# A change to a kernel

A Trainium2 kernel in Tile for eight cores. Each change is traced through the code before it is run; then its result is given, and at the end why.

## The inputs

From the reference program:

~~~python
kernel_name = 'mk_xattn_ffn_d1_seqx_r4_4917d7'
~~~

The reference program's inputs, by name, type and shape, before any split over the cores:

~~~text
x: bfloat16 [16, 256, 256]
ctx_768: bfloat16 [16, 256, 192]
L0_xattn_w_q: bfloat16 [256, 1024]
L0_xattn_w_k: bfloat16 [192, 1024]
L0_xattn_w_v: bfloat16 [192, 1024]
L0_xattn_w_o: bfloat16 [1024, 256]
L0_xattn_b_o: bfloat16 [256]
L0_ffn_router_w: bfloat16 [256, 8]
L0_ffn_router_b: bfloat16 [8]
L0_ffn_w1: bfloat16 [8, 256, 1024]
L0_ffn_b1: bfloat16 [8, 1024]
L0_ffn_w2: bfloat16 [8, 1024, 256]
L0_ffn_b2: bfloat16 [8, 256]
~~~

## The kernel

This version passes the check below.

~~~python
import concourse.bass as bass
from concourse import mybir
from concourse.alu_op_type import AluOpType as A
from concourse.bass import IndirectOffsetOnAxis
AF = mybir.ActivationFunctionType
AX = mybir.AxisListType
BF = mybir.dt.bfloat16
F32 = mybir.dt.float32
U32 = mybir.dt.uint32
CORES = ("core_a", "core_b", "hbm")
NT = 4
NSL = 5
ROW = 136
EPS = 1e-5
BIG = 65536.0
EXT = 272
CR = 1.5 * 2.0 ** 30
def input_shard_spec():
    return {
        "x": (CORES, None, None),
        "ctx_768": (CORES, None, None),
        "L0_ffn_w1": (CORES, None, None),
        "L0_ffn_b1": (CORES, None),
        "L0_ffn_w2": (CORES, None, None),
        "L0_ffn_b2": (CORES, None),
    }
def kernel(tc, ins, outs):
    nc = tc.nc
    out = outs[0]
    V, S, P, T = nc.vector, nc.scalar, nc.gpsimd, nc.tensor
    with (
        tc.sbuf_pool(name="const", bufs=1) as cp,
        tc.sbuf_pool(name="work", bufs=2) as wp,
        tc.sbuf_pool(name="prob", bufs=4) as pp,
        tc.psum_pool(name="ps_s", bufs=2) as ps_s,
        tc.psum_pool(name="ps_o", bufs=1) as ps_o,
        tc.psum_pool(name="ps_m", bufs=2) as ps_m,
        tc.tile_pool(name="dram", bufs=1, space=bass.MemoryType.DRAM) as dp,
    ):
        pid = V.partition_id()
        def load(eng, name, shape, src, dt=BF):
            t = cp.tile(shape, dt, name=name)
            eng.dma_start(out=t[:], in_=src)
            return t
        x_src = ins["x"].rearrange("b (t p) d -> p b t d", p=128)
        c_src = ins["ctx_768"].rearrange("b (t p) d -> p b t d", p=128)
        wk_src = ins["L0_xattn_w_k"].rearrange("(k p) n -> p k n", p=96)
        wv_src = ins["L0_xattn_w_v"].rearrange("(k p) n -> p k n", p=96)
        wq_src = ins["L0_xattn_w_q"].rearrange("(k p) n -> p k n", p=128)
        xt = [cp.tile([128, 2, 256], BF, name=f"xt{b}") for b in range(2)]
        ctx = [cp.tile([128, 2, 192], BF, name=f"ctx{b}") for b in range(2)]
        wk, wv, wq = [], [], []
        nc.sync.dma_start(out=xt[0][:], in_=x_src[:, 0])
        nc.scalar.dma_start(out=ctx[0][:], in_=c_src[:, 0])
        sl = [slice(h * 512, (h + 1) * 512) for h in range(2)]
        wk.append(load(nc.sync, "wk0", [96, 2, 512], wk_src[:, :, sl[0]]))
        wv.append(load(nc.scalar, "wv0", [96, 2, 512], wv_src[:, :, sl[0]]))
        wq.append(load(nc.sync, "wq0", [128, 2, 512], wq_src[:, :, sl[0]]))
        nc.sync.dma_start(out=xt[1][:], in_=x_src[:, 1])
        wv.append(load(nc.sync, "wv1", [96, 2, 512], wv_src[:, :, sl[1]]))
        nc.sync.dma_start(out=ctx[1][:], in_=c_src[:, 1])
        wk.append(load(nc.sync, "wk1", [96, 2, 512], wk_src[:, :, sl[1]]))
        wq.append(load(nc.sync, "wq1", [128, 2, 512], wq_src[:, :, sl[1]]))
        S.preload_act_table_set("natural_log_exp_and_others")
        epst = cp.tile([128, 1], F32, name="epst")
        V.memset(epst[:], EPS)
        mhalf = cp.tile([128, 1], F32, name="mhalf")
        P.memset(mhalf[:], -0.5)
        onesb = cp.tile([128, 128], BF, name="onesb")
        V.memset(onesb[:], 1.0)
        ident = cp.tile([128, 128], BF, name="ident")
        P.affine_select(out=ident[:], in_=onesb[:], pattern=[[-1, 128]], compare_op=A.is_equal,
                        fill=0.0, base=0, channel_multiplier=1)
        bo = load(nc.sync, "bo", [128, 256], ins["L0_xattn_b_o"][None, :].broadcast_to([128, 256]))
        rw = cp.tile([128, 2, 9], BF, name="rw")
        P.memset(rw[:, :, 8:9], 1.0)
        nc.sync.dma_start(out=rw[:, :, 0:8], in_=ins["L0_ffn_router_w"].rearrange("(k p) n -> p k n", p=128))
        boc = load(nc.sync, "boc", [128, 2], ins["L0_xattn_b_o"].rearrange("(k p) -> p k", p=128))
        rb = load(nc.sync, "rb", [128, 8], ins["L0_ffn_router_b"][None, :].broadcast_to([128, 8]))
        wo = cp.tile([128, 8, EXT], BF, name="wo")
        nc.sync.dma_start(out=wo[:, :, 0:256], in_=ins["L0_xattn_w_o"].rearrange("(k p) n -> p k n", p=128))
        bocb = cp.tile([128, 2, 128], BF, name="bocb")
        P.tensor_copy(bocb[:], boc[:, :, None].broadcast_to([128, 2, 128]))
        b1 = load(nc.sync, "b1", [128, 8], ins["L0_ffn_b1"].rearrange("o (m p) -> p (o m)", p=128))
        b2 = load(nc.sync, "b2", [1, 256], ins["L0_ffn_b2"][:, :])
        w1 = load(nc.sync, "w1", [128, 2, 1024], ins["L0_ffn_w1"].rearrange("o (k p) n -> p (o k) n", p=128))
        w2 = load(nc.sync, "w2", [128, 8, 256], ins["L0_ffn_w2"].rearrange("o (k p) n -> p (o k) n", p=128))
        def konst(name, shape, dt, pattern, base, cm):
            t = cp.tile(shape, dt, name=name)
            P.iota(t[:], pattern=pattern, base=base, channel_multiplier=cm, allow_small_or_imprecise_dtypes=True)
            return t
        mones = cp.tile([128, 128], BF, name="mones")
        P.memset(mones[:], -1.0)
        ntri = cp.tile([128, 128], BF, name="ntri")
        P.affine_select(out=ntri[:], in_=mones[:], pattern=[[-1, 128]], compare_op=A.is_gt,
                        fill=0.0, base=0, channel_multiplier=1)
        P.affine_select(out=ntri[:], in_=ntri[:], pattern=[[-1, 128]], compare_op=A.not_equal,
                        fill=-BIG, base=0, channel_multiplier=1)
        iota1 = konst("iota1", [128, 128, 8], BF, [[1, 128], [0, 8]], 1, 0)
        iotac = konst("iotac", [128, NSL], F32, [[128, NSL]], int(CR), 0)
        kinds = cp.tile([128, 32, 2], F32, name="kinds")
        for b in range(2):
            P.iota(kinds[:].rearrange("p (r b j) k -> p r b j k", b=2, j=2)[:, :, b, :, 0], pattern=[[256, 8], [128, 2]],
                   base=b * 2048 - 8192, channel_multiplier=0, allow_small_or_imprecise_dtypes=True)
        P.iota(kinds[:, :, 1], pattern=[[0, 32]], base=0, channel_multiplier=1, allow_small_or_imprecise_dtypes=True)
        ones32 = cp.tile([128, 32], F32, name="ones32")
        P.memset(ones32[:], 1.0)
        xs = cp.tile([128, NSL, ROW], F32, name="xs")
        P.memset(xs[:], 0.0)
        Yb = dp.tile([4096, 256], BF, name="Yb")
        b1f = cp.tile([128, 8], F32, name="b1f")
        P.tensor_copy(b1f[:], b1[:])
        xb = cp.tile([128, NT, EXT], F32, name="xb")
        def late():
            P.memset(xb[:, :, 264:EXT], 0.0)
            for b in range(2):
                P.tensor_tensor(xb[:, 2 * b:2 * b + 2, 0:256], xt[b][:], bo[:, None, :].broadcast_to([128, 2, 256]), A.add)
        def late_zero():
            zero = cp.tile([128, 2048], BF, name="zero")
            P.memset(zero[:], 0.0)
            for i in range(4):
                nc.gpsimd.dma_start(out=Yb[i * 1024:(i + 1) * 1024, :].rearrange("(p f) d -> p (f d)", p=128), in_=zero[:])
        rs1 = []
        def ln_stats(src, js, nm):
            n = len(js)
            st = cp.tile([128, n, 6], F32, name="st" + nm)
            mv = cp.tile([128, n, 2], F32, name="mv" + nm)
            for i, j in enumerate(js):
                V.bn_stats(st[:, i, :], src[:, j, 0:256])
            for i, j in enumerate(js):
                V.bn_aggr(mv[:, i, :], st[:, i, :])
            rs = cp.tile([128, n], F32, name="rs" + nm)
            if nm in ("x0", "r1"):
                lv = cp.tile([128, n], F32, name="lv" + nm)
                S.activation(lv[:], mv[:, :, 1], AF.Ln, bias=epst[:])
                S.activation(rs[:], lv[:], AF.Exp, scale=-0.5)
            else:
                P.tensor_tensor(rs[:], mv[:, :, 1], epst[:].broadcast_to([128, n]), A.add)
                last = P.tensor_tensor(rs[:], rs[:], mhalf[:].broadcast_to([128, n]), A.pow)
                if nm == "x1":
                    rs1.append(last.ins)
            return mv, rs
        cT = [cp.tile([96, 2, 256], BF, name=f"cT{b}") for b in range(2)]
        xT = [cp.tile([128, 2, 256], BF, name=f"xT{b}") for b in range(2)]
        def ctx_T(b):
            pc = ps_m.tile([128, 2, 256], BF, name="pc", tag="m")
            for k in range(2):
                for j in range(2):
                    T.transpose(pc[0:96, k, j * 128:(j + 1) * 128], ctx[b][:, j, k * 96:(k + 1) * 96], ident[:])
            (S.copy if b == 0 else V.tensor_copy)(cT[b][:], pc[0:96])
        def norm_x(b, st):
            mv, rs = st
            xh = cp.tile([128, 2, 256], BF, name=f"xh{b}")
            for j in range(2):
                V.tensor_scalar(xh[:, j, :], xt[b][:, j, :], mv[:, j, 0:1], rs[:, j:j + 1], A.subtract, A.mult)
            return xh
        def x_T(b, xh):
            pc = ps_m.tile([128, 2, 256], BF, name="pc", tag="m")
            for k in range(2):
                for j in range(2):
                    T.transpose(pc[:, k, j * 128:(j + 1) * 128], xh[:, j, k * 128:(k + 1) * 128], ident[:])
            V.tensor_copy(xT[b][:], pc[:])
        vv = cp.tile([128, NT, 1024], BF, name="vv")
        aT = cp.tile([128, 8, 512], BF, name="aT")
        ls = cp.tile([128, 16, 256], F32, name="ls")
        def warm(n):
            ps = ps_s.tile([128, 2, 2, 256], F32, name="ps", tag="s")
            for _ in range(n):
                T.matmul(ps[:, 0, 0, 0:128], onesb[:], onesb[:], start=True, stop=True)
        def proj0(w, inT, nm):
            pk = ps_s.tile([128, 2, 2, 256], F32, name="p0" + nm, tag="s")
            ts = []
            for hp in range(2):
                for k in range(2):
                    T.matmul(pk[:, hp, 0, :], w[0][:, k, hp * 128:(hp + 1) * 128], inT[:, k, :], start=(k == 0), stop=(k == 1))
            for hp in range(2):
                t = cp.tile([128, 256], BF, name=f"{nm}{hp}")
                (V.tensor_copy if nm == "q0" and hp == 0 else S.copy)(t[:], pk[:, hp, 0, :])
                ts.append(t[:])
            return ts
        def proj_qk(b, hp):
            h, c = hp // 4, slice((hp % 4) * 128, (hp % 4 + 1) * 128)
            pk = ps_m.tile([128, 2, 256], F32, name="pk", tag="m")
            for k in range(2):
                T.matmul(pk[:, 0, :], wk[h][:, k, c], cT[b][:, k, :], start=(k == 0), stop=(k == 1))
            for k in range(2):
                T.matmul(pk[:, 1, :], wq[h][:, k, c], xT[b][:, k, :], start=(k == 0), stop=(k == 1))
            kq = pp.tile([128, 2, 256], BF, name="kq")
            V.tensor_copy(kq[:], pk[:])
            return kq[:, 0, :], kq[:, 1, :]
        def proj_v(j, h):
            pv = ps_o.tile([128, 512], F32, name="pv", tag="o0")
            t = slice((j % 2) * 128, (j % 2 + 1) * 128)
            for k in range(2):
                T.matmul(pv[:], cT[j // 2][:, k, t], wv[h][:, k, :], start=(k == 0), stop=(k == 1))
            return lambda eng: eng(vv[:, j, h * 512:(h + 1) * 512], pv[:])
        def scores(kq):
            ps = ps_s.tile([128, 2, 2, 256], F32, name="ps", tag="s")
            for kt in range(2):
                for h in range(2):
                    r = slice(h * 64, (h + 1) * 64)
                    T.matmul(ps[:, h, kt, :], kq[0][r, kt * 128:(kt + 1) * 128], kq[1][r, :], start=True, stop=True)
            pT = pp.tile([128, 2, 2, 256], BF, name="pT")
            S.activation(pT[:].rearrange("p a b c -> p (a b c)"), ps[:].rearrange("p a b c -> p (a b c)"), AF.Exp, scale=0.125)
            return pT
        def attnv(s, pTs):
            b, hp0 = divmod(2 * s, 8)
            su = ps_o.tile([128, 2, 256], F32, name="su", tag="o0")
            av = ps_o.tile([128, 2, 256], F32, name="av", tag="o1")
            for i in range(2):
                for kt in range(2):
                    for h in range(2):
                        T.matmul(su[h * 64:(h + 1) * 64, i, :], onesb[:, 0:64], pTs[i][:, h, kt, :],
                                 start=(kt == 0), stop=(kt == 1))
            for i in range(2):
                for kt in range(2):
                    for h in range(2):
                        c = (2 * (hp0 + i) + h) * 64
                        T.matmul(av[h * 64:(h + 1) * 64, i, :], vv[:, 2 * b + kt, c:c + 64], pTs[i][:, h, kt, :],
                                 start=(kt == 0), stop=(kt == 1))
            l = ls[:, 2 * s:2 * s + 2, :]
            S.activation(l, su[:], AF.Ln)
            rc = wp.tile([128, 2, 256], F32, name="rc")
            S.activation(rc[:], l, AF.Exp, scale=-1.0)
            return lambda: V.tensor_tensor(aT[:, hp0:hp0 + 2, b * 256:(b + 1) * 256], av[:], rc[:], A.mult)
        x2 = cp.tile([128, NT, EXT], F32, name="x2")
        hx = cp.tile([128, NT, ROW], F32, name="hx")
        csn = cp.tile([128, 8], F32, name="csn")
        woT = cp.tile([128, 2, 1024], BF, name="woT")
        def wo_T(k):
            pc = ps_m.tile([128, 1024], BF, name="pc", tag="m")
            for hp in range(8):
                T.transpose(pc[:, hp * 128:(hp + 1) * 128], wo[:, hp, k * 128:(k + 1) * 128], ident[:])
            V.tensor_copy(woT[:, k, :], pc[:])
        def xraw_T(b):
            pc = ps_m.tile([128, 2, 256], BF, name="pc", tag="m")
            for k in range(2):
                for j in range(2):
                    T.transpose(pc[:, k, j * 128:(j + 1) * 128], xt[b][:, j, k * 128:(k + 1) * 128], ident[:])
            xr = cp.tile([128, 2, 256], BF, name=f"xr{b}")
            S.copy(xr[:], pc[:])
            return xr
        def router_weights(xrs):
            pb = ps_m.tile([128, 13, 9], F32, name="pb", tag="m")
            for hp in range(8):
                for k in range(2):
                    T.matmul(pb[:, hp, :], woT[:, k, hp * 128:(hp + 1) * 128], rw[:, k, :], start=(k == 0), stop=(k == 1))
            for k in range(2):
                T.matmul(pb[:, 8, :], onesb[:], rw[:, k, :], start=(k == 0), stop=(k == 1))
            for j in range(NT):
                for k in range(2):
                    T.matmul(pb[:, 9 + j, :], xrs[j // 2][:, k, (j % 2) * 128:(j % 2 + 1) * 128], rw[:, k, :], start=(k == 0), stop=False)
                for k in range(2):
                    T.matmul(pb[:, 9 + j, :], bocb[:, k, :], rw[:, k, :], start=False, stop=(k == 1))
            G = cp.tile([128, 13, 9], F32, name="G")
            V.tensor_copy(G[:], pb[:])
            P.tensor_scalar(csn[:], G[:, 8, 0:8], -1.0 / 256, None, A.mult)
            w8 = cp.tile([128, 13, 8], F32, name="w8")
            P.tensor_tensor(w8[:], G[:, :, 8:9].broadcast_to([128, 13, 8]), csn[:, None, :].broadcast_to([128, 13, 8]), A.mult)
            P.tensor_tensor(w8[:], w8[:], G[:, :, 0:8], A.add)
            P.tensor_copy(wo[:, :, 256:264], w8[:, 0:8, :])
            P.tensor_tensor(wo[:, :, 264:272], w8[:, 0:8, :], wo[:, :, 256:264], A.subtract)
            P.tensor_copy(xb[:, :, 256:264], w8[:, 9:13, :])
        def w_o(j, hps=range(8), pw=None):
            if pw is None:
                pw = ps_m.tile([128, EXT], F32, name="pw", tag="m")
            for hp in hps:
                T.matmul(pw[:], aT[:, hp, j * 128:(j + 1) * 128], wo[:, hp, :], start=(hp == 0), stop=(hp == 7))
            if hps[-1] == 7:
                V.tensor_tensor(x2[:, j, :], pw[:], xb[:, j, :], A.add)
            return pw
        sel = cp.tile([128, 8, NT], BF, name="sel")
        lgs = {}
        def select(b):
            js = (2 * b, 2 * b + 1)
            mv, rs = ln_stats(x2, js, f"r{b}")
            lg = cp.tile([128, 2, 8], F32, name=f"lg{b}")
            mx = cp.tile([128, 2, 8], F32, name=f"mx{b}")
            V.tensor_tensor(lg[:], x2[:, 2 * b:2 * b + 2, 256:264], x2[:, 2 * b:2 * b + 2, 264:272], A.add)
            for i in range(2):
                V.scalar_tensor_tensor(lg[:, i, :], lg[:, i, :], rs[:, i:i + 1], rb[:], A.mult, A.add)
            for i in range(2):
                V.max(mx[:, i, :], lg[:, i, :])
            V.tensor_tensor(sel[:, :, 2 * b:2 * b + 2].rearrange("p e j -> p j e"), lg[:], mx[:, :, 1:2].broadcast_to([128, 2, 8]), A.is_ge)
            lgs[b] = mv, rs, lg, mx
        def gates(b):
            mv, rs, lg, mx = lgs[b]
            dl = cp.tile([128, 2, 8], F32, name=f"dl{b}")
            V.tensor_tensor(dl[:], lg[:], mx[:, :, 0:1].broadcast_to([128, 2, 8]), A.subtract)
            ex = cp.tile([128, 2, 8], F32, name=f"ex{b}")
            last_exp = S.activation(ex[:], dl[:], AF.Exp)
            for i in range(2):
                (V if b else P).tensor_scalar(hx[:, 2 * b + i, 0:128].bitcast(BF), x2[:, 2 * b + i, 0:256], mv[:, i, 0:1], rs[:, i:i + 1], A.subtract, A.mult)
            sm = cp.tile([128, 2], F32, name=f"sm{b}")
            V.reduce_sum(sm[:], ex[:], axis=AX.X)
            rc4 = cp.tile([128, 2], F32, name=f"rc4{b}")
            V.reciprocal(rc4[:], sm[:])
            for i in range(2):
                V.tensor_scalar(hx[:, 2 * b + i, 128:136], ex[:, i, :], rc4[:, i:i + 1], None, A.mult)
            return last_exp
        X = dp.tile([4096, ROW], F32, name="X")
        M = cp.tile([128, 8, NT], BF, name="M")
        Yr = [cp.tile([128, 8, 2, 256], BF, name=f"Yr{b}") for b in range(2)]
        fin = [cp.tile([128, 2, 256], BF, name=f"fin{b}") for b in range(2)]
        every = [cp.tile([128, 8, 2, 256], BF, name=f"every{b}") for b in range(2)]
        shared = [t[:] for t in (M, X, *Yr, *every)]
        with tc.collective(replica_groups=[list(range(8))], shared_outs=shared, sems=8) as cc:
            def dispatch(b):
                n = cc.remote_dma_broadcast_einops(X[b * 2048:(b + 1) * 2048, :], hx[:, 2 * b:2 * b + 2, :], remote_sem=cc.sems[2 + b],
                                                   repeat="R p j f -> S (R j p) f")
                cc.wait_inc(cc.sems[2 + b], n, acquire=[X[:]])
            vjobs = [(1, 0), (0, 1), (1, 1), (2, 0), (3, 0), (2, 1), (3, 1), ()]
            ET = mybir.EngineType
            with tc.manual_schedule(engines={ET.PE, ET.Activation, ET.DVE}):
                warm(20)
                xh = norm_x(0, ln_stats(xt[0], range(2), "x0"))
                ctx_T(0)
                warm(6)
                x_T(0, xh)
                k0 = proj0(wk, cT[0], "k0")
                kqs = list(zip(k0, proj0(wq, xT[0], "q0")))
                proj_v(0, 0)(V.tensor_copy)
                pTs, xrs, pws, mult = {}, [], None, {}
                for s in range(8):
                    pTs[s] = [scores(kq) for kq in kqs]
                    if s > 1:
                        mult[s - 2]()
                    if vjobs[s]:
                        proj_v(*vjobs[s])(V.tensor_copy)
                    if s < 7:
                        b, hp = divmod(2 * s + 2, 8)
                        kqs = [proj_qk(b, hp), proj_qk(b, hp + 1)]
                    if s > 0:
                        mult[s - 1] = attnv(s - 1, pTs[s - 1])
                    if s == 0:
                        st = ln_stats(xt[1], range(2), "x1")
                    if s == 1:
                        ctx_T(1)
                        xh = norm_x(1, st)
                    if s == 2:
                        x_T(1, xh)
                    if s == 3:
                        with tc.issue_after(rs1[0]):
                            late()
                            late_zero()
                    if s in (3, 4):
                        wo_T(s - 3)
                        xrs.append(xraw_T(s - 3))
                    if s == 5:
                        router_weights(xrs)
                    if s == 6:
                        w_o(0)
                        w_o(1)
                    if s == 7:
                        select(0)
                        pws = [w_o(j, range(4)) for j in (2, 3)]
                        mult[6]()
                mult[7] = attnv(7, pTs[7])
                for j in (2, 3):
                    w_o(j, range(4, 6), pws[j - 2])
                mult[7]()
                for j in (2, 3):
                    w_o(j, range(6, 8), pws[j - 2])
                gates(0)
                select(1)
                n = cc.remote_dma_broadcast_einops(M[:], sel[:], remote_sem=cc.sems[0], rearrange="R p S j -> S p R j")
                cc.wait_inc(cc.sems[0], n, acquire=[M[:]])
                dispatch(0)
                last_exp = gates(1)
                dispatch(1)
            with tc.issue_after(last_exp.ins):
                S.preload_act_table(AF.Gelu)
            pp1 = ps_o.tile([128, 2, 32], F32, name="pp1", tag="o0")
            T.matmul(pp1[:, 1, :], onesb[:], M[:], start=True, stop=True)
            T.matmul(pp1[:, 0, :], ntri[:], M[:], start=True, stop=True)
            sc = cp.tile([128, 32], F32, name="sc")
            V.tensor_tensor_scan(sc[:], ones32[:], pp1[:, 1], 0.0, A.mult, A.add)
            w = cp.tile([128, 32], F32, name="w")
            V.tensor_tensor(w[:], sc[:], pp1[:, 0], A.add)
            t = cp.tile([128, 32], F32, name="t")
            V.tensor_scalar(t[:], w[:], BIG - 64.5, CR, A.add, A.add)
            t2 = cp.tile([128, 32], F32, name="t2")
            V.tensor_scalar(t2[:], t[:], CR, BIG, A.subtract, A.subtract)
            bb = cp.tile([128, 32], BF, name="bb")
            V.tensor_tensor(bb[:], w[:], t2[:], A.subtract)
            oha = cp.tile([128, 32, NSL], F32, name="oha")
            V.tensor_tensor(oha[:], t[:, :, None].broadcast_to([128, 32, NSL]), iotac[:, None, :].broadcast_to([128, 32, NSL]), A.is_equal)
            rhs = cp.tile([128, 32, 2, NSL], BF, name="rhs")
            for k in range(2):
                P.tensor_tensor(rhs[:, :, k, :], oha[:], kinds[:, :, k:k + 1].broadcast_to([128, 32, NSL]), A.mult)
            pi = ps_o.tile([128, 2, NSL], F32, name="pi", tag="o1")
            for q in range(4):
                ohb = cp.tile([128, 128, 8], BF, name=f"ohb{q}")
                V.tensor_tensor(ohb[:], iota1[:], bb[:, None, 8 * q:8 * q + 8].broadcast_to([128, 128, 8]), A.is_equal)
                for g in range(8):
                    T.matmul(pi[:], ohb[:, :, g], rhs[:, 8 * q + g], start=(q + g == 0), stop=(q + g == 10))
            r5 = cp.tile([128, 2, NSL], F32, name="r5")
            V.tensor_copy(r5[:], pi[:])
            idx = cp.tile([128, NSL], U32, name="idx")
            V.scalar_tensor_tensor(idx[:], r5[:, 0, :], 8192.0, r5[:, 1, :], A.add, A.add)
            for a in range(NSL):
                P.indirect_dma_start(out=xs[:, a, :], out_offset=None, in_=X[:, :],
                                     in_offset=IndirectOffsetOnAxis(ap=idx[:, a:a + 1], axis=0),
                                     bounds_check=4095, oob_is_err=False)
            xsT = cp.tile([128, 2, 640], BF, name="xsT")
            gate = cp.tile([128, NSL, 1], F32, name="gate")
            for a in range(NSL):
                pc = ps_m.tile([128, 2, 128], BF, name="pcs", tag="m")
                for k in range(2):
                    T.transpose(pc[:, k, :], xs[:, a, k * 64:(k + 1) * 64].bitcast(BF), ident[:])
                V.tensor_copy(xsT[:, :, a * 128:(a + 1) * 128], pc[:])
                V.tensor_copy(gate[:, a, :], xs[:, a, bass.ds(pid + 128, 1)])
            hT = cp.tile([128, 8, 640], BF, name="hT")
            ys = cp.tile([128, NSL, 256], BF, name="ys")
            for lo_, hi_ in ((0, 256), (256, 640)):
                for m in range(8):
                    ph = ps_s.tile([128, 512], F32, name="ph", tag="s")
                    for k in range(2):
                        T.matmul(ph[:, 0:hi_ - lo_], w1[:, k, m * 128:(m + 1) * 128], xsT[:, k, lo_:hi_], start=(k == 0), stop=(k == 1))
                    S.activation(hT[:, m, lo_:hi_], ph[:, 0:hi_ - lo_], AF.Gelu, bias=b1f[:, m:m + 1])
                for a in range(lo_ // 128, hi_ // 128):
                    py = ps_o.tile([128, 256], F32, name="py", tag=f"o{a % 2}")
                    T.matmul(py[:], onesb[0:1, :], b2[:], start=True, stop=False)
                    for m in range(8):
                        T.matmul(py[:], hT[:, m, a * 128:(a + 1) * 128], w2[:, m, :], start=False, stop=(m == 7))
                    V.tensor_scalar(ys[:, a, :], py[:], gate[:, a, :], None, A.mult)
                    st = P.indirect_dma_start(out=Yb[:, :], out_offset=IndirectOffsetOnAxis(ap=idx[:, a:a + 1], axis=0),
                                              in_=ys[:, a, :], in_offset=None, bounds_check=4095, oob_is_err=False)
                    if a > 0:
                        tc.declare_no_dep(st.ins, group="scatter", reason="the scatters write different rows")
                    tc.add_to_no_dep_group("scatter", st.ins)
            ns = [cc.remote_dma_broadcast_einops(Yr[b][:], Yb[b * 2048:(b + 1) * 2048, :], remote_sem=cc.sems[4 + b],
                                                 rearrange="R (S j p) f -> S p R j f", sizes={"j": 2, "p": 128}) for b in range(2)]
            for b in range(2):
                cc.wait_inc(cc.sems[4 + b], ns[b], acquire=[Yr[b][:]])
                pf = ps_m.tile([128, 512], F32, name="pf", tag="m")
                for r in range(8):
                    T.matmul(pf[:], ident[:], Yr[b][:, r].rearrange("p a b -> p (a b)"), start=(r == 0), stop=(r == 7))
                V.tensor_tensor(fin[b][:], pf[:].rearrange("p (a b) -> p a b", a=2), x2[:, 2 * b:2 * b + 2, 0:256], A.add)
                n = cc.remote_dma_broadcast_einops(every[b][:], fin[b][:], remote_sem=cc.sems[6 + b], repeat="R p j f -> S p R j f")
                cc.wait_inc(cc.sems[6 + b], n, acquire=[every[b][:]])
                for j in range(2):
                    (nc.sync if j == 0 else nc.scalar).dma_start(
                        out=out[:, :, :].rearrange("(r b) (j p) f -> b j p r f", b=2, p=128)[b, j], in_=every[b][:, :, j, :])
~~~

## The check

Each version is built for the chip and then run in the instruction-level simulator with its race detector on. The run must end, and the outputs must be finite and agree with the reference within bounds. A version can fail by a data race, a semaphore race, a deadlock, NaN or inf, wrong values, a read of memory that it has not written, or a refusal by the build. The simulator fills memory that was never written with NaN and refuses most reads of bytes that still belong to an earlier tile. Tile gives a tile its slot at its first write; tiles of one tag take their slots in the order in which the code first writes them, while other ready work may be reordered; a deadlock over slots is found when the kernel is built. The race detector takes semaphore waits and drains, with what follows from them, as order. Queue order serves between TensorE's matmuls and transposes, except in the row-tile case below; on another engine it does not order a compute instruction's write after an earlier compute instruction's read, whatever the distance. It also counts as data races, when nothing orders them, two engines on one PSUM bank and 32-partition quadrant, reads included; two matmuls from different row tiles of one tiling mode into one bank and quadrant; and two Pool instructions in which different Q7 cores both read or both write the same 16 partitions, the cores being counted from each operand's start partition. A wait on an engine's compute instruction covers its earlier compute instructions. Most reads of SBUF or PSUM bytes last written under another tensor's name are refused, padding included.

## Change 1, to the kernel above

~~~diff
--- before.py
+++ after.py
@@ -13,6 +13,7 @@
 ROW = 136
 EPS = 1e-5
 BIG = 65536.0
+LIMIT = 1e15
 EXT = 272
 CR = 1.5 * 2.0 ** 30
 def input_shard_spec():
@@ -194,14 +195,16 @@
             for k in range(2):
                 T.matmul(pv[:], cT[j // 2][:, k, t], wv[h][:, k, :], start=(k == 0), stop=(k == 1))
             return lambda eng: eng(vv[:, j, h * 512:(h + 1) * 512], pv[:])
-        def scores(kq):
+        acc = cp.tile([128, 2, 12], F32, name="acc")
+        def scores(i, kq):
             ps = ps_s.tile([128, 2, 2, 256], F32, name="ps", tag="s")
             for kt in range(2):
                 for h in range(2):
                     r = slice(h * 64, (h + 1) * 64)
                     T.matmul(ps[:, h, kt, :], kq[0][r, kt * 128:(kt + 1) * 128], kq[1][r, :], start=True, stop=True)
             pT = pp.tile([128, 2, 2, 256], BF, name="pT")
-            S.activation(pT[:].rearrange("p a b c -> p (a b c)"), ps[:].rearrange("p a b c -> p (a b c)"), AF.Exp, scale=0.125)
+            S.activation(pT[:].rearrange("p a b c -> p (a b c)"), ps[:].rearrange("p a b c -> p (a b c)"), AF.Exp, scale=0.125,
+                         accum_out=acc[:, i // 8, i % 8:i % 8 + 1])
             return pT
         def attnv(s, pTs):
             b, hp0 = divmod(2 * s, 8)
@@ -221,8 +224,47 @@
             l = ls[:, 2 * s:2 * s + 2, :]
             S.activation(l, su[:], AF.Ln)
             rc = wp.tile([128, 2, 256], F32, name="rc")
-            S.activation(rc[:], l, AF.Exp, scale=-1.0)
+            S.activation(rc[:], l, AF.Exp, scale=-1.0, accum_out=acc[:, b, 8 + s % 4:9 + s % 4])
             return lambda: V.tensor_tensor(aT[:, hp0:hp0 + 2, b * 256:(b + 1) * 256], av[:], rc[:], A.mult)
+        def unsafe(b):
+            ok = cp.tile([128, 12], BF, name=f"ok{b}")
+            V.tensor_scalar(ok[:], acc[:, b, :], LIMIT, None, A.is_lt)
+            pk = ps_m.tile([128, 12], F32, name="pk", tag="m")
+            T.matmul(pk[0:1, :], onesb[:, 0:1], ok[:], start=True, stop=True)
+            cnt = cp.tile([1, 1], mybir.dt.int32, name=f"cnt{b}")
+            cf = cp.tile([1, 1], F32, name=f"cf{b}")
+            V.reduce_sum(cf[:], pk[0:1, :], axis=AX.X)
+            V.tensor_copy(cnt[:], cf[:])
+            return nc.values_load(cnt[0:1, 0:1], min_val=0, max_val=128 * 12) != 128 * 12
+        def safe_attention(b):
+            for hp in range(8):
+                kq = proj_qk(b, hp)
+                for h in range(2):
+                    r = slice(h * 64, (h + 1) * 64)
+                    ps = ps_s.tile([128, 2, 256], F32, name="pss", tag="s")
+                    for qt in range(2):
+                        T.matmul(ps[:, qt, :], kq[1][r, qt * 128:(qt + 1) * 128], kq[0][r, :], start=True, stop=True)
+                    nm = wp.tile([128, 2], F32, name="nm")
+                    V.reduce_max(nm[:], ps[:], axis=AX.X)
+                    V.tensor_scalar(nm[:], nm[:], -0.125, None, A.mult)
+                    p = wp.tile([128, 2, 256], BF, name="psafe")
+                    sm = wp.tile([128, 2], F32, name="smsafe")
+                    for qt in range(2):
+                        S.activation(p[:, qt, :], ps[:, qt, :], AF.Exp, scale=0.125, bias=nm[:, qt:qt + 1], accum_out=sm[:, qt:qt + 1])
+                    V.reciprocal(sm[:], sm[:])
+                    for qt in range(2):
+                        V.tensor_scalar(p[:, qt, :], p[:, qt, :], sm[:, qt:qt + 1], None, A.mult)
+                    pt = ps_o.tile([128, 2, 256], BF, name="ptsafe", tag="o0")
+                    for kt in range(2):
+                        for qt in range(2):
+                            T.transpose(pt[:, kt, qt * 128:(qt + 1) * 128], p[:, qt, kt * 128:(kt + 1) * 128], ident[:])
+                    pts = wp.tile([128, 2, 256], BF, name="ptss")
+                    V.tensor_copy(pts[:], pt[:])
+                    av = ps_o.tile([128, 256], F32, name="avsafe", tag="o1")
+                    for kt in range(2):
+                        c = (2 * hp + h) * 64
+                        T.matmul(av[r, :], vv[:, 2 * b + kt, c:c + 64], pts[:, kt, :], start=(kt == 0), stop=(kt == 1))
+                    V.tensor_copy(aT[r, hp, b * 256:(b + 1) * 256], av[r, :])
         x2 = cp.tile([128, NT, EXT], F32, name="x2")
         hx = cp.tile([128, NT, ROW], F32, name="hx")
         csn = cp.tile([128, 8], F32, name="csn")
@@ -322,7 +364,7 @@
                 proj_v(0, 0)(V.tensor_copy)
                 pTs, xrs, pws, mult = {}, [], None, {}
                 for s in range(8):
-                    pTs[s] = [scores(kq) for kq in kqs]
+                    pTs[s] = [scores(2 * s + i, kq) for i, kq in enumerate(kqs)]
                     if s > 1:
                         mult[s - 2]()
                     if vjobs[s]:
@@ -349,6 +391,8 @@
                     if s == 5:
                         router_weights(xrs)
                     if s == 6:
+                        with tc.If(unsafe(0), preferred_fallthrough_block=False):
+                            safe_attention(0)
                         w_o(0)
                         w_o(1)
                     if s == 7:
@@ -363,6 +407,11 @@
                     w_o(j, range(6, 8), pws[j - 2])
                 gates(0)
                 select(1)
+                with tc.If(unsafe(1), preferred_fallthrough_block=False):
+                    safe_attention(1)
+                    for j in (2, 3):
+                        w_o(j)
+                    select(1)
                 n = cc.remote_dma_broadcast_einops(M[:], sel[:], remote_sem=cc.sems[0], rearrange="R p S j -> S p R j")
                 cc.wait_inc(cc.sems[0], n, acquire=[M[:]])
                 dispatch(0)
~~~

### Trace

1. The hunks, in order.
 - A constant `LIMIT = 1e15`.
 - `acc` is a new [128, 2, 12] F32 tile. `scores` takes an index `i` and adds `accum_out` into column `i % 8` of row `i // 8`.
 - `attnv` adds an `accum_out` on its Exp, into column `8 + s % 4` of row `b`.
 - `unsafe(b)` is new: tiles `ok`, `cnt`, `cf`, a PSUM tile `pk` on tag "m", and a register load.
 - `safe_attention(b)` is new: `kq` from pool `pp`; PSUM `pss` on tag "s", `ptsafe` on "o0", `avsafe` on "o1"; `wp` tiles `nm`, `psafe`, `smsafe`, `ptss`. It writes `aT`.
 - The call to `scores` passes `2 * s + i`.
 - At `s == 6` an `If` holding `safe_attention(0)` precedes `w_o(0)`.
 - After the first `select(1)`, a second `If` holds `safe_attention(1)`, `w_o(2)`, `w_o(3)` and another `select(1)`.

2. Is every column of `acc` written before `unsafe` reads it? `scores` at s = 0 gives i = 0, 1, so row 0 columns 0, 1; s = 3 gives i = 6, 7, row 0 columns 6, 7; s = 4 gives i = 8, 9, row 1 columns 0, 1; s = 7 gives i = 14, 15, row 1 columns 6, 7. `attnv(s)` has `b = 2 * s // 8`: s = 0..3 fill row 0 columns 8..11, and s = 4..7 fill row 1 columns 8..11. `unsafe(0)` is called at s = 6, after `attnv(5)`. `unsafe(1)` comes after `attnv(7)`. Each row's 12 columns are complete.

3. Is the count right? `ok` is 1.0 for each value below `LIMIT`. `T.matmul(pk[0:1, :], onesb[:, 0:1], ok[:], ...)` sums 128 partitions, and `reduce_sum` adds 12 columns: 128 * 12 = 1536, exact in F32. With ordinary inputs the condition is false. `tensor_copy` converts to int32 in SBUF. The VectorE operands are legal: one PSUM input in the reduction. Nothing fails in the arithmetic.

4. What is the PSUM budget? `ps_s` has 2 buffers of [128, 2, 2, 256] F32, 4096 bytes each, so 4 banks. `ps_o` has `bufs=1` with tags "o0" and "o1", 2 banks. `ps_m` has 2 buffers, 2 banks. All 8 banks are taken, and each "o" tag has exactly one slot. `pss` is 2048 bytes, `ptsafe` 1024 and `avsafe` 1024, so the sizes fit the existing slots. Occupancy then decides.

5. Who holds "o1" at the first `If`? The loop is run by hand.
 - s = 1: `mult[0] = attnv(0, ...)` writes `av` for step 0 into "o1"; its reader is the returned lambda, `V.tensor_tensor(aT[...], av[:], rc[:], A.mult)`, which is not yet emitted.
 - s = 2: `mult[s - 2]()` is `mult[0]()`, emitting that read; then `attnv(1)` takes "o1".
 - s = 5: `mult[3]()`, then `attnv(4)` takes "o1".
 - s = 6: `mult[4]()`, then `mult[5] = attnv(5, pTs[5])` takes "o1". `mult[5]()` is emitted only at s = 7, by `if s > 1: mult[s - 2]()`.
 So when the body of `if s == 6:` is traced, the `av` of step 5 is written and its reader lies in the future.

6. Does `safe_attention(0)` need that slot? Its first trip, hp = 0, h = 0, has `av = ps_o.tile([128, 256], F32, name="avsafe", tag="o1")` and then `T.matmul(av[r, :], ...)`. Its first write needs the sole "o1" slot. The slot is free only when the earlier tile's last accessor, `mult[5]`, is done. `mult[5]` is a VectorE instruction emitted after the whole `If`.

7. Could other ready work be moved to break this? The region is `tc.manual_schedule(engines={ET.PE, ET.Activation, ET.DVE})`, which by its name and engine list keeps these three in code order. The `If` is one discrete unit whose inside cannot be interleaved with instructions outside, so `mult[5]` cannot run in the middle. Could `mult[5]` be hoisted before the `If`? In code order the DVE has the `If` body's `reduce_max`, `tensor_copy(aT[r, hp, ...], av[r, :])` and the rest first. `avsafe`'s matmul waits for `mult[5]`, and `mult[5]` stands behind the DVE instructions of the body, the last of which wait for `avsafe`. That closes a cycle.

8. Does it matter that the branch is not taken on this data? Slots are assigned when the kernel is built, and both paths are built. The allocation inside the body must be satisfied regardless of the condition. The cycle is therefore met at build time.

9. The "o0" slot at the same place: `su` of `attnv(5)` is read by `S.activation(l, su[:], AF.Ln)`, already emitted, so `ptsafe` can follow. Tag "s": the scores of s = 6 were already read by their Exp, so `pss` has free slots. Pool `pp`, `kq`: the two tiles for s = 7 are live, made at s = 6 by `kqs = [proj_qk(b, hp), proj_qk(b, hp + 1)]`; two of the four slots stay free for `safe_attention`. These close.

10. Second `If`: `mult[7]()` is emitted before it, so "o1" is free, and `pws` is finished by `w_o(j, range(6, 8), ...)`. The second `select(1)`, however, makes new tiles `lg1`, `mx1`, `mvr1`, `rsr1` in `cp` with one buffer, and `lgs[b] = mv, rs, lg, mx` replaces the Python record. `gates(1)` then reads those new tiles, written only inside the untaken branch; the bytes were last written under the first tiles. That looks like a refused read at run time, but it lies after the build.

11. The printed lines do not show how `tc.If` behaves inside `manual_schedule`, nor `values_load`.

12. Ranking: the "o1" cycle at s = 6 is certain in code order and found at the build, before the stale read in `gates(1)` can occur in the simulator. The forecast is a deadlock over the PSUM slot "o1", with the refused read of step 10 as the next fault.

Verdict before the run: it deadlocks (chance of passing: 5 in 100).

### Result

The version deadlocked.

~~~text
concourse.bass_interp.DeadlockException: Deadlock detected!
Tile kq_784 (needed by I-778, BassTileConditionalBlock from kernel.py::394) is waiting for a slot of tag 'kq' (without tag= or offset=, a tile's tag is its name) of pool 'prob' (bufs=4); only 2 of that tag's slots are held (by kq_726, kq_733), but this control-flow block can't start until as many are free as its body uses.
If the tiles on a line above must be live at the same time, raise bufs= for their tag or give some of them another tag.
Core 0, ins I-1220, InstMatmult from kernel.py::310 deadlocked waiting for instruction I-809, InstTensorCopy from kernel.py::267 to complete in instruction I-1220
Core 0, ins I-1220, InstMatmult from kernel.py::310 deadlocked waiting for instruction I-833, InstTensorCopy from kernel.py::267 to complete in instruction I-1220
Core 0, ins I-1220, InstMatmult from kernel.py::310 deadlocked waiting for instruction I-778, BassTileConditionalBlock from kernel.py::394 to start in instruction I-1220
Core 0, ins I-1220, InstMatmult from kernel.py::310 deadlocked waiting for instruction I-1165, InstMatmult from kernel.py::186 to start in instruction I-1220
Core 0, ins I-1221, InstMatmult from kernel.py::310 deadlocked waiting for instruction I-1165, InstMatmult from kernel.py::186 to start in instruction I-1221
Core 0, ins I-1221, InstMatmult from kernel.py::310 deadlocked waiting for instruction I-1220, InstMatmult from kernel.py::310 to start in instruction I-1221
Core 0, ins I-1222, InstMatmult from kernel.py::310 deadlocked waiting for instruction I-94
~~~

## Trying a fix

The message names tag 'kq' at the first `If`, line 394: it needs as many free slots as its body uses. `safe_attention(0)` calls `proj_qk` eight times, cycling through all four slots of tag 'kq' in pool 'prob', while kq_726 and kq_733 wait for `scores` at s = 7, behind the `If`. Step 9 counted two free slots as enough; the added `If` sets this off. "o1" closes a second cycle there: `mult[5]` reads `av` only at s = 7. The message is cut after I-1222. The branch needs its own kq tag and `mult[5]()` emitted before it; moving the `If` past `w_o(0)` would leave those products stale. The second branch's `select(1)` makes fresh tiles, unwritten when the branch is skipped, that `gates(1)` reads; one `select(1)` after the join cures that.

~~~diff
--- before.py
+++ after.py
@@ -180,5 +180,5 @@
                 ts.append(t[:])
             return ts
-        def proj_qk(b, hp):
+        def proj_qk(b, hp, tag="kq"):
             h, c = hp // 4, slice((hp % 4) * 128, (hp % 4 + 1) * 128)
             pk = ps_m.tile([128, 2, 256], F32, name="pk", tag="m")
@@ -187,5 +187,5 @@
             for k in range(2):
                 T.matmul(pk[:, 1, :], wq[h][:, k, c], xT[b][:, k, :], start=(k == 0), stop=(k == 1))
-            kq = pp.tile([128, 2, 256], BF, name="kq")
+            kq = pp.tile([128, 2, 256], BF, name="kq", tag=tag)
             V.tensor_copy(kq[:], pk[:])
             return kq[:, 0, :], kq[:, 1, :]
@@ -239,5 +239,5 @@
         def safe_attention(b):
             for hp in range(8):
-                kq = proj_qk(b, hp)
+                kq = proj_qk(b, hp, "kqsafe")
                 for h in range(2):
                     r = slice(h * 64, (h + 1) * 64)
@@ -366,5 +366,5 @@
                 for s in range(8):
                     pTs[s] = [scores(2 * s + i, kq) for i, kq in enumerate(kqs)]
-                    if s > 1:
+                    if 1 < s < 7:
                         mult[s - 2]()
                     if vjobs[s]:
@@ -392,4 +392,5 @@
                         router_weights(xrs)
                     if s == 6:
+                        mult[5]()
                         with tc.If(unsafe(0), preferred_fallthrough_block=False):
                             safe_attention(0)
@@ -407,10 +408,9 @@
                     w_o(j, range(6, 8), pws[j - 2])
                 gates(0)
-                select(1)
                 with tc.If(unsafe(1), preferred_fallthrough_block=False):
                     safe_attention(1)
                     for j in (2, 3):
                         w_o(j)
-                    select(1)
+                select(1)
                 n = cc.remote_dma_broadcast_einops(M[:], sel[:], remote_sem=cc.sems[0], rearrange="R p S j -> S p R j")
                 cc.wait_inc(cc.sems[0], n, acquire=[M[:]])
~~~

At the first `If` the tags "kqsafe", "m", "s", "o0" and "o1" of its body then have no reader left behind it, and `select(1)` runs once on either path. The new tag costs 4 slots of 1 KiB per partition, which fits by a rough total near 185 KiB of about 208. The open risk is how the register load and the join behave inside `manual_schedule`, which the deadlock may have hidden. Chance of passing: 72 in 100.

The patched version passed the check.

The run confirms that the patched version builds and passes; it was not run on a chip. The patch cures the fault for the check. It gives up the place of `mult[5]()` after the s = 7 scores, and the first `select(1)` ahead of the second `If`. No hunk was tested alone, so the "o1" and `select(1)` repairs are unproven singly; "all four slots" is the likely demand, not a printed one.

## Why change 1 failed

The deciding rule is in the message: a control-flow block starts only when its whole body's slots are free, so in this manual order a reader on one of the ordered engines that is traced after the block cannot release one. Before the change no block stood in the loop; each `kq` waited alone for its own slot, and manual order put the readers of the older tiles first.

On a chip. The build stops while the instructions are being ordered, so no program exists and nothing reaches a chip.

The trace in hindsight. Steps 5 to 7 decided the forecast, by a slot other than the reported one: a tile live across the first `If`, with its reader behind it.

Step 9 is false at "two of the four slots stay free for `safe_attention`. These close." Two are free, but the block needs more before it starts.

Step 12 names "a deadlock over the PSUM slot "o1"", which is not the slot of the message. The `o1` cycle fits the code, but no run shows it alone.

Step 7 read the schedule's order "by its name and engine list", a guess that the result supports. It puts the wait at the matmul of `avsafe` inside the body; by the message's rule the block waits before it starts, which closes the cycle all the same.

The stale read in step 10 was never run: the build stopped first, and the patched version calls `select(1)` once, after the join.

To carry over. When a conditional block is put into a manually ordered loop, list for every pool tag its body uses the tiles still live across the block, and compare the free slots with what the whole body demands, not with what one trip holds.
